# A change to a kernel

A Trainium2 kernel in raw Bass. Each change is traced through the code before it is run; then its result is given, and at the end why.

## The inputs

The reference program's inputs, by name, type and shape:

~~~text
x: float32 [8, 512, 256]
cond_256: float32 [8, 64]
L0_cond_attn_gamma_w: float32 [256, 64]
L0_cond_attn_beta_w: float32 [256, 64]
L0_cond_W_q: float32 [256, 256]
L0_cond_W_k: float32 [256, 256]
L0_cond_W_v: float32 [256, 256]
L0_cond_W_o: float32 [256, 256]
L0_cond_attn_alpha_w: float32 [256, 64]
L0_cond_ffn_gamma_w: float32 [256, 64]
L0_cond_ffn_beta_w: float32 [256, 64]
L0_cond_gate_w: float32 [1024, 256]
L0_cond_hidden_w: float32 [1024, 256]
L0_cond_out_w: float32 [256, 1024]
L0_cond_out_b: float32 [256]
L0_cond_ffn_alpha_w: float32 [256, 64]
L1_cond_weight: float32 [256]
L1_cond_bias: float32 [256]
L1_cond_lin_w: float32 [256, 64]
L1_cond_lin_b: float32 [256]
~~~

## The kernel

This version passes the check below. Parts that the changes do not touch are left out, as marked.

~~~python
from contextlib import ExitStack
import concourse.bass as bass
from concourse import mybir
F32 = mybir.dt.float32
F32R = mybir.dt.float32r
ALU = mybir.AluOpType
ACT = mybir.ActivationFunctionType
AX = mybir.AxisListType
P = 128
B = 8
T = 512
D = 256
KC = D // P
TT = T // P
NH = 16
DH = D // NH
HG = 4
NG = NH // HG
DT = 64
VW = DH + 1
HID = 4 * D
JC = HID // P
EPS_RMS = 1e-6
EPS_LN = 1e-5
SCALE = (NH / D) ** 0.5
UNITS = NG * TT
NU = B * UNITS
DS = T * NH // 2 // P
HT = T // 2
PIECES = 12
PIECE_AT = (1, 3, 4, 5, 6, 7, 8, 9, 11, 12, 16, 18)
LEAD = 6
LEAD_IN = 10
GH_AT = 28
LAG = 2
NE = 2 * B * JC
TAIL = NU - GH_AT
LAST = GH_AT + LAG + NE + 6
SCHEDULE = (("TR", 1, 1), ("FT", 1, -2), ("MT", 1, 0), ("Q", 0, 1), ("V", 0, 1), ("K", 0, 1), ("MT", 2, 0), ("WO", 0, -1),
            ("WO", 1, -1), ("FT", 0, -1), ("MT", 3, 0), ("Q", 1, 1), ("V", 1, 1), ("K", 1, 1), ("MT", 0, 1),
            ("TR", 0, 2))
PRO = [("COEF", 0, 0), ("TR", 0, 0), ("TR", 1, 0), ("Q", 0, 0), ("K", 0, 0), ("Q", 1, 0), ("K", 1, 0), ("V", 0, 0),
       ("V", 1, 0), ("COEF", 1, 0), ("TAB", 0, 0), ("MT", 0, 0), ("TR", 0, 1)]
MOVED = {("FT", 1, B - 2): NU - 3, ("FT", 1, B - 1): NU + 13, ("WO", 0, B - 1): NU + 6, ("WO", 1, B - 1): NU + 7}
MOVED_TO = {n: job for job, n in MOVED.items()}
def job_at(n):
    if n in MOVED_TO:
        return MOVED_TO[n]
    kind, i, d = SCHEDULE[n % UNITS]
    b = n // UNITS + d
    return (kind, i, b) if n >= 0 and 0 <= b < B and (kind, i, b) not in MOVED else None
MIDDLE = {0: (("TR", 1, 1),), 1: (("MT", 1, 0), ("Q", 0, 1)), 3: (("V", 0, 1),), 4: (("K", 0, 1),),
          5: (("MT", 2, 0), ("Q", 1, 1)), 7: (("WO", 0, -1),), 8: (("WO", 1, -1),), 9: (("MT", 3, 0), ("FT", 0, -1)),
          11: (("V", 1, 1),), 12: (("K", 1, 1),), 13: (("MT", 0, 1), ("FT", 1, -1)), 15: (("TR", 0, 2),)}
TURN = {GH_AT: [("K", 1, 2)], GH_AT + 1: [("MT", 0, 2)], GH_AT + 2: [("V", 1, 2)], GH_AT + 6: [("FT", 1, 0)]}
def jobs_at(n):
    if n in TURN:
        return TURN[n]
    if GH_AT <= n < NU:
        b = n // UNITS
        return [(kind, i, b + d) for kind, i, d in MIDDLE.get(n % UNITS, ()) if 0 <= b + d < B]
    return [job_at(n)] if job_at(n) else []
JOB_UNIT = {job: n for n in range(LAST) for job in jobs_at(n)}
JOBS = PRO + list(JOB_UNIT)
JOB_NO = {job: no + 1 for no, job in enumerate(JOBS)}
CH = 4
CHUNKS = TAIL // JC * JC // CH
CHUNK_AT = GH_AT + CH + 1
RING = 5
def chunk_at(n):
    c = (n - CHUNK_AT) // CH
    return c if n >= CHUNK_AT and (n - CHUNK_AT) % CH == 0 and c < CHUNKS else None
def order_at(n):
    jobs = jobs_at(n)
    chunk = [("F", chunk_at(n))] if chunk_at(n) is not None else []
    return [job for job in jobs if job[0] == "MT"] + chunk + [job for job in jobs if job[0] != "MT"]
def late_job(n):
    if GH_AT <= n < NU and n % 2 and order_at(n) and order_at(n)[-1][0] in ("Q", "FT", "TR"):
        return order_at(n)[-1]
    return None
SC = sorted([(CHUNK_AT + CH * c, 0, ("F", c)) for c in range(CHUNKS)]
            + [(GH_AT + LAG + JC * (hf + 1), 0, ("H", hf)) for hf in range(CHUNKS * CH // JC, 2 * B)]
            + [(n, 1, job) for job, n in JOB_UNIT.items() if job[0] == "WO"])
SC_NO = {what: no + 1 for no, (_, _, what) in enumerate(SC)}
def last_part(hf):
    return ("F", (hf + 1) * JC // CH - 1) if (hf + 1) * JC <= CHUNKS * CH else ("H", hf)
def build(nc, dram):
    with ExitStack() as ctx:
        def sb(name, shape, dt=F32):
            return ctx.enter_context(nc.sbuf_tensor(name, shape, dt))
        def ps(name, shape):
            return ctx.enter_context(nc.psum_tensor(name, shape, F32))
        def sem(name):
            return ctx.enter_context(nc.semaphore(name))
# ... lines 95 to 155 left out
        ps_m = ps("ps_m", [P, 2, T])
# ... lines 157 to 161 left out
        stack_d = nc.dram_tensor("stack_scratch", (2, 2, HG, P * T), F32, kind="Internal").ap()
        o_d = nc.dram_tensor("out_scratch", (2, 2, P, T), F32, kind="Internal").ap()
        tab_d = nc.dram_tensor("table_scratch", (4, B, D), F32, kind="Internal").ap()
        r_d = nc.dram_tensor("reciprocal_scratch", (2, P * DS), F32, kind="Internal").ap()
# ... lines 166 to 190 left out
        def writes(b, q):
            return 4 * b + q - 2
        def reads(b, g):
            return b - (g < 2)
        def w_first(w, k):
            return w[:, 0, 2 * P * k:2 * P * (k + 1)].rearrange("p (g i n) -> p g i n", g=2, i=2)
        def w_first_raw(k):
            return w_raw[:, k, 0:2, 0:P].rearrange("p i (g n) -> p g i n", g=2)
        def pair_of(mp):
            if mp < 2 * TT:
                return mp % TT, mp // TT
            return mp // 2, mp % 2
        def maxima_at(n):
            if n < 2:
                return range(LEAD_IN + 3 * n, LEAD_IN + 3 * n + 3)
            if n < GH_AT:
                return range(2 * (n + LEAD), 2 * (n + LEAD) + 2)
            if n < GH_AT + 2:
                first = 2 * (GH_AT + LEAD) + 3 * (n - GH_AT)
                return range(first, first + 3)
            return range(2 * (n + LEAD + 1), min(2 * (n + LEAD + 1) + 2, 2 * NU))
        turn = []
        for n in range(GH_AT):
            maxima = list(maxima_at(n))
            turn += [("S", 2 * n), ("M", maxima[0]), ("S", 2 * n + 1)] + [("M", mp) for mp in maxima[1:]]
        turn_no = {what: no for no, what in enumerate(turn)}
        def in_turn(no):
            return (ps_s, ps_m, ps_x)[no % 3]
        def score_pair(n, j):
            return in_turn(turn_no["S", 2 * n + j]) if n < GH_AT else ps_s
        def max_pair(mp):
            if mp < LEAD_IN:
                return (ps_m, ps_x)[mp % 2]
            return in_turn(turn_no["M", mp]) if mp < 2 * (GH_AT + LEAD) else ps_m
        def last_in(kind, bank):
            return max(i for no, (k, i) in enumerate(turn) if k == kind and in_turn(no) is bank)
        def gh_banks(e):
            return ps_x if e < TAIL else (ps_m, ps_x, ps_s)[(e - TAIL) % 3]
        def g_part(e):
            return gh_banks(e)[:, 0, 0:HT]
        def h_part(e):
            return gh_banks(e)[:, 1, 0:HT]
        def o_read_c(c):
            return on_lo[:, c, :].bitcast(F32)
        def qk_stage(b, q):
            if b > 0:
                return qk_hi[:], qk_lo[:]
            return (a[:, q % 2, :] for a in ((first_hi, first_lo) if q < 2 else (on_hi, on_lo)))
        def stack_direct(queue, g, j, i):
            hi, lo = (a.bitcast(F32) for a in qk_stage(0, g))
            r = 64 * i + 32 * j
            for t, src in enumerate(((hi, lo, hi), (hi, hi, lo))[i]):
                queue.dma_start((qs, ks)[i][t::4, g, j].bitcast(F32), src[r:r + 32]).then_inc(direct_in[g][j], 16)
        def first_max_rows(queue, hl):
            r = 4 * hl + 3
            queue.wait_ge((m_hi_r, m_lo_r)[hl], 1)
            queue.dma_start(qs[r:r + 65:64, 0].rearrange("s j n -> s (j n)").bitcast(F32),
                            m_hl[:, hl, :].bitcast(F32)).then_inc(m_in, 16)
        def store_last(queue, t):
            queue.wait_ge(z_last_r, 3 + t)
            queue.dma_start(dram["out"][B - 1][:, 2 + t, :], xr[:, (B - 1) % 2, 2 + t]).then_inc(out_w[1][(B - 1) % 2], 16)
        def gh_user(e):
            users = [d for d in range(e) if gh_banks(d) is gh_banks(e)]
            return users[-1] if users else None
        block = ctx.enter_context(nc.Block())
        @block.sync
        def _(sp):
# ... lines 258 to 277 left out
            def stack_write(b, q):
                i, c = q % 2, q // 2
                sp.wait_ge(qk_lo_r, 4 * b + q + 1)
                for g in (2 * c, 2 * c + 1):
                    if reads(b, g) > 0:
                        sp.wait_ge(stack_in[g], 32 * reads(b, g))
                rows = stack_d[i, c].rearrange("j (r t n) -> (j r) t n", t=4, n=T)
                hi, lo = qk_stage(b, q)
                for t, src in enumerate(((hi, lo, hi), (hi, hi, lo))[i]):
                    sp.dma_start(rows[:, t, :], src.bitcast(F32)).then_inc(scr_w, 16)
# ... lines 288 to 297 left out
            def max_rows(b, g):
                n = NG * b + g
                for hl, made in ((0, m_hi_r), (1, m_lo_r)):
                    r = 4 * hl + 3
                    sp.wait_ge(made, n + 1)
                    sp.dma_start(qs[r:r + 65:64, g].rearrange("s j n -> s (j n)").bitcast(F32),
                                 m_hl[:, hl, :].bitcast(F32)).then_inc(m_in, 16)
            def o_write(b, g):
                sp.wait_ge(o_r, NG * b + g + 1)
                if b > 0:
                    sp.wait_ge(den_in, 16 * (2 * (b - 1) + g // 2 + 1))
                    sp.wait_ge(oc_in, 16 * (2 * (b - 1) + g // 2 + 1))
                sp.dma_start(o_d[g // 2, g % 2], o_raw[:]).then_inc(o_w, 16)
            def o_read(b, c):
                k = 2 * b + c
                sp.wait_ge(o_w, 16 * (NG * b + 2 * c + 2))
                sp.wait_ge(rec_w, 16 * k)
                sp.dma_start(d_s[:], o_d[c].rearrange("g (i r) (e n) -> (g i) r e n", r=2 * DH, n=DS)[:, DH])\
                  .then_inc(den_in, 16)
                if b > 0:
                    sp.wait_ge(job_full, JOB_NO["WO", 1, b - 1])
                else:
                    sp.wait_ge(scr_w, 48 * 2)
                rows = o_d[c].rearrange("g (i k d) n -> k (g i) d n", i=HG, k=2)
                sp.dma_start(o_read_c(c), rows[0]).then_inc(oc_in, 16)
            def rec_write(b, c):
                k = 2 * b + c
                sp.wait_ge(rec_r, k + 1)
                if b > 0:
                    sp.wait_ge(rec_in, 16 * (k - 1))
                sp.dma_start(r_d[c].rearrange("(p n) -> p n", n=DS), d_s[:]).then_inc(rec_w, 16)
            def rec_read(b, c):
                k = 2 * b + c
                sp.wait_ge(rec_w, 16 * (k + 1))
                sp.wait_ge(olo_r, k)
                sp.dma_start(d_c[:], r_d[c].rearrange("(h r n) -> h r n", r=1, n=T)
                             .broadcast_to([NH // 2, DH, T])).then_inc(rec_in, 16)
# ... lines 335 to 345 left out
            def load_xa(b):
                sp.wait_ge(xhat_r, TT * b)
                sp.dma_start(xa[:], dram["x"][b]).then_inc(xa_in, 16)
            def load_xr(b, h):
                if b < 2:
                    sp.wait_ge(piece_lo, PIECES - 2 if b == 0 else PIECES)
                else:
                    sp.wait_ge(out_w[h][b % 2], 16 * (b // 2))
                sp.dma_start(xr[:, b % 2, 2 * h:2 * h + 2], dram["x"][b][:, 2 * h:2 * h + 2, :]).then_inc(xr_in[h][b % 2], 16)
            def load_tab_a(b):
                if b > 0:
                    sp.wait_ge(bias_r, 2 * b)
                sp.dma_start(tab_a[:], tab_d[0:2, b, :].partition_broadcast(P)).then_inc(tab_a_in, 16)
            def load_tab_b(b):
                if b > 0:
                    sp.wait_ge(z_r, 8 * b)
                sp.dma_start(tab_b[:], tab_d[3, b, :].partition_broadcast(P)).then_inc(tab_b_in, 16)
            def load_tab_f(b):
                if b > 0:
                    sp.wait_ge(sc_r, SC_NO[last_part(2 * b - 1)])
                sp.dma_start(tab_f[:], tab_d[2, b, :].partition_broadcast(P)).then_inc(tab_f_in, 16)
            def swap_halves(b, h):
                hf = 2 * b + h
                sp.wait_ge(n2_lo_r, 2 * (hf + 1))
                if b > 0:
                    sp.wait_ge(gh_full, JC * (hf - 1))
                for r in range(2):
                    sp.dma_start(n2_x[64 * r:64 * r + 64, h].bitcast(F32), n2[64 - 64 * r:128 - 64 * r, h].bitcast(F32))\
                      .then_inc(n2_x_in[h], 16)
            def store(b, h):
                if 2 * b + h == 2 * B - 1:
                    store_last(sp, 0)
                    return
                sp.wait_ge(z_r, 4 * (2 * b + h + 1))
                sp.dma_start(dram["out"][b][:, 2 * h:2 * h + 2, :], xr[:, b % 2, 2 * h:2 * h + 2]).then_inc(out_w[h][b % 2], 16)
# ... lines 381 to 398 left out
            def unit(n):
                b, u = n // UNITS, n % UNITS
                def at(k, d):
                    return u == k and 0 <= b + d < B
                if at(0, 0) and b > 1:
                    stack_read(b, 3)
                if at(0, -1):
                    o_write(b - 1, 3)
                if at(1, -1) and b > 1:
                    o_read(b - 1, 1)
                if at(2, -3):
                    store(b - 3, 1)
                if at(2, -2):
                    load_tab_b(b - 2)
                if late_job(n - 2) and late_job(n - 2)[:2] == ("FT", 1):
                    swap_halves(late_job(n - 2)[2], 1)
                if n > NU and job_at(n - 1) == ("FT", 1, B - 1):
                    swap_halves(B - 1, 1)
                if ("FT", 1, 0) in jobs_at(n - 1):
                    swap_halves(0, 1)
                if at(2, 0):
                    max_rows(b, 1)
                if n == UNITS + 2:
                    o_read(0, 1)
                    stack_read(1, 3)
                if at(3, -1) and b > 1:
                    rec_write(b - 1, 1)
                    rec_read(b - 1, 1)
                if at(3, -1) and b > 1:
# ... lines 428 to 444 left out
                    stack_read(b + 1, 0)
                if at(7, 1) and n >= GH_AT:
                    stack_write(b + 1, 2)
                if at(8, 1):
                    stack_read(b + 1, 1)
                if at(8, 0):
                    o_write(b, 1)
                if at(9, 0) and b > 0:
                    o_read(b, 0)
                if at(10 if n < GH_AT or n >= NU else 11, -1) and JOB_UNIT["FT", 0, b - 1] + 3 > n:
                    swap_halves(b - 1, 0)
                if at(10, 0):
                    max_rows(b, 3)
                if n == 10:
                    o_read(0, 0)
                if at(11, 0) and b > 0:
                    rec_write(b, 0)
                    rec_read(b, 0)
                if at(11, 1) and n < GH_AT:
                    stack_write(b + 1, 2)
                if at(12, -2):
                    store(b - 2, 0)
                if at(12, 0):
                    o_write(b, 2)
                if n == 13:
                    rec_write(0, 0)
                    rec_read(0, 0)
                if at(13, 0):
                    load_xr(b, 0)
                if at(13, 1):
                    stack_write(b + 1, 3)
                if at(14, 1):
                    max_rows(b + 1, 0)
                if at(14 if b > 1 else 15, 1):
                    stack_read(b + 1, 2)
                if at(15, 3):
                    load_xa(b + 3)
                if at(15, 0):
                    load_tab_a(b)
# ... lines 484 to 494 left out
        def _(pool):
# ... lines 496 to 506 left out
            def root(out, var, eps, made):
                roots[0] += 1
                pool.tensor_scalar(out, var, eps, None, ALU.add).then_inc(eps_r, 1)
                pool.wait_ge(eps_r, roots[0])
                pool.tensor_tensor(out, out, minus_half[:, 0:out.shape[1]], ALU.pow).then_inc(made, 1)
            def root1(b):
                pool.wait_ge(sq1, TT * (b + 1))
                if b > 1:
                    pool.wait_ge(xhat_r, TT * (b - 1))
                root(rstd1[:, b % 2], ss1[:, b % 2], EPS_RMS, rstd1_r)
            def n_low(b, k):
                pool.wait_ge(yn_r, 2 * b + k + 1)
                if b > 0:
                    pool.wait_ge(job_full, JOB_NO["V", 1, b - 1])
                pool.tensor_tensor(n_lo[:, k, :], y_n[:, k, :], n_hi[:, k, :].bitcast(F32), ALU.subtract)\
                    .then_inc(n_lo_r, 1)
# ... lines 523 to 530 left out
            def split_piece(w):
                pool.wait_ge(piece_in[w % 4], 32 * (w // 4 + 1) if w < 8 else 80)
                if w < 8:
                    cols = slice(T * (w % 2), T * (w % 2) + T)
                    hi, lo = gh_hi[:, w // 2, cols], gh_lo[:, w // 2, cols]
                else:
                    rows = slice(2 * (w - 8), 2 * (w - 8) + 2)
                    hi, lo = (a[:, rows].rearrange("p j n -> p (j n)") for a in (ow_hi, ow_lo))
                pool.tensor_copy(hi, piece[:, w % 4]).then_inc(piece_hi, 1)
                pool.wait_ge(piece_hi, w + 1)
                pool.tensor_tensor(lo, piece[:, w % 4], hi.bitcast(F32), ALU.subtract).then_inc(piece_lo, 1)
            def a_low(e):
                pool.wait_ge(a_hi_r, e + 1)
                if e >= RING:
                    pool.wait_ge(f_done, e - RING + 1)
                pool.tensor_tensor(a_lo[:, e % RING, :], act_y[:, e % 2, :], a_hi[:, e % RING, :].bitcast(F32), ALU.subtract)\
                    .then_inc(a_lo_r, 1)
            def o_norm(b, c):
                k = 2 * b + c
                pool.wait_ge(oc_in, 16 * (k + 1))
                pool.wait_ge(rec_in, 16 * (k + 1))
                pool.tensor_tensor(d_c[:], o_read_c(c), d_c[:], ALU.mult).then_inc(omul_r, 1)
            def o_low(b, c):
                pool.wait_ge(ohi_r, 2 * b + c + 1)
                pool.tensor_tensor(on_lo[:, c, :], d_c[:], on_hi[:, c, :].bitcast(F32), ALU.subtract).then_inc(olo_r, 1)
            def add_to_x(what):
                hf = {"F": what[1] * CH // JC, "H": what[1]}.get(what[0])
                b, h = (what[2], what[1]) if what[0] == "WO" else (hf // 2, hf % 2)
                pool.wait_ge(sc_r, SC_NO[what])
                if what[0] == "WO":
                    pool.wait_ge(xr_in[h][b % 2], 16 * (b // 2 + 1))
# ... lines 562 to 565 left out
            def root2(b, h):
                pool.wait_ge(sq2, 2 * (2 * b + h + 1))
                root(rstd2[:, h], ss2[:, h], EPS_RMS, rstd2_r)
# ... lines 569 to 577 left out
            def add_bias(b, h):
                hf = 2 * b + h
                pool.wait_ge(fx_r, 2 * (hf + 1))
                pool.wait_ge(tab_a_in, 16 * (b + 1))
                xs = xr[:, b % 2, 2 * h:2 * h + 2]
                pool.tensor_tensor(xs, xs, tab_a[:, 1:2, :].broadcast_to([P, 2, D]), ALU.add).then_inc(bias_r, 1)
            def n2_low(b, h):
                hf = 2 * b + h
                for k in range(KC):
                    pool.wait_ge(yf_r, 2 * hf + k + 1)
                    pool.tensor_tensor(n2_lo[:, h, k, :], y_f[:, k, :], n2_hi[:, h, k, :].bitcast(F32), ALU.subtract)\
                        .then_inc(n2_lo_r, 1)
            def moments(b, h):
                hf = 2 * b + h
                pool.wait_ge(mv_r, 2 * (hf + 1))
                pool.tensor_scalar(centre[:], mv[:, :, 0], -1.0, None, ALU.mult).then_inc(centre_r, 1)
                root(rstd3[:], mv[:, :, 1], EPS_LN, rstd3_r)
            def normalise(b, h):
                hf = 2 * b + h
                pool.wait_ge(centre_r, hf + 1)
                pool.wait_ge(rstd3_r, hf + 1)
                for t in range(2):
                    xs = xr[:, b % 2, 2 * h + t]
                    pool.tensor_scalar(xs, xs, centre[:, t:t + 1], rstd3[:, t:t + 1], ALU.add, ALU.mult).then_inc(z_r, 1)
            def weigh(b, h):
# ... lines 603 to 610 left out
                if hf == 2 * B - 2:
                    pool.wait_ge(a_tail_r, NE - TAIL)
                pool.tensor_tensor(xs, xs, tab_b[:].unsqueeze(1).broadcast_to([P, 2, D]), ALU.add).then_inc(z_r, 1)
            for i, made in enumerate((rstd_first_r, rstd1_r)):
# ... lines 615 to 630 left out
            def unit(n):
                b, u = n // UNITS, n % UNITS
                e = n - GH_AT - 1
                def at(k, d):
                    return u == k and 0 <= b + d < B
                if at(0, 1):
                    n_low(b + 1, 0)
                if at(1, 1):
                    n_low(b + 1, 1)
                if ("FT", 1, 0) in jobs_at(n - 1):
                    n2_low(0, 1)
                if at(5 if b == 1 else 4, -1):
                    o_norm(b - 1, 1)
                if at(10, -1) and n < GH_AT:
                    n2_low(b - 1, 0)
                if at(11, -2):
                    moments(b - 2, 0)
                    normalise(b - 2, 0)
                if at(10, 2):
                    root1(b + 2)
                if at(12, -1) and n < NU:
                    norm2(b - 1, 1)
                if at(15 if b == 0 else 13, 0):
                    o_norm(b, 0)
                if chunk_at(n - 1) is not None:
                    add_to_x(("F", chunk_at(n - 1)))
                if 0 <= e < TAIL:
                    a_low(e)
                if n in PIECE_AT:
                    split_piece(PIECE_AT.index(n))
                if late_job(n - 1) and late_job(n - 1)[0] == "FT":
                    n2_low(late_job(n - 1)[2], late_job(n - 1)[1])
                if at(1, -3) and b - 3 < B - 1:
                    moments(b - 3, 1)
                    normalise(b - 3, 1)
                    weigh(b - 3, 1)
                if at(1, 0) and b > 0:
                    v_copy(b, 3)
                if at(6 if b == 1 else 5, -1):
                    o_low(b - 1, 1)
                if at(6, -2) and n >= NU:
                    add_to_x(("H", 2 * (b - 2)))
                if at(7, -1) and n < NU:
                    add_to_x(("WO", 0, b - 1))
                if at(8, -1) and n < NU:
                    norm2(b - 1, 0)
                    add_to_x(("WO", 1, b - 1))
                if n == NU + 7:
                    root2(B - 1, 0)
# ... lines 680 to 699 left out
        def _(act):
# ... lines 701 to 705 left out
            def square(x, out, made, unread):
                squared[0] += 1
                if squared[0] > 1:
                    act.wait_ge(sq1, sum_sq[0])
                    act.wait_ge(sq2, sum_sq[1])
                act.activation(unread, x, ACT.Square, scale=1.0 / DH, accum_out=out).then_inc(made, 1)
                sum_sq[0 if made is sq1 else 1] += 1
# ... lines 713 to 723 left out
            def square2(b, h, t):
                if t == 0:
                    act.wait_ge(x_add, SC_NO["WO", h, b])
                    if b > 0:
                        act.wait_ge(rstd2_r, 2 * (b - 1) + h + 1)
                square(xr[:, b % 2, 2 * h + t], ss2[:, h, t:t + 1], sq2, junk)
            def norm2(h):
                hf = 2 * (B - 1) + h
                act.wait_ge(rstd2_r, hf + 1)
                act.wait_ge(n2_lo_r, 2 * hf)
                for t in range(2):
                    act.activation(fx[:, t, :], xr[:, (B - 1) % 2, 2 * h + t], ACT.Copy, scale=rstd2[:, h, t:t + 1])\
                       .then_inc(fx_r, 1)
# ... lines 737 to 744 left out
            def y_high(b, k, bank):
                act.wait_ge(job_full, JOB_NO["TR", k, b])
                act.activation(n_hi[:, k, :], bank, ACT.Identity, scale=coef[:, 0, k, b:b + 1], bias=coef[:, 1, k, b:b + 1])\
                    .then_inc(n_hi_r, 1)
            def qk_high(b, q, bank):
                act.wait_ge(job_full, JOB_NO["QK"[q % 2], q // 2, b])
                if b > 0:
                    act.wait_ge(scr_w, 48 * writes(b, q))
                hi, _ = qk_stage(b, q)
                act.activation(hi, bank, ACT.Copy).then_inc(qk_hi_r, 1)
            def v_evac(b, w, bank):
                act.wait_ge(job_full, JOB_NO["V", w, b])
                if b > 0:
                    act.wait_ge(v_c, NG * b)
                act.activation(v_st[:, 2 * w:2 * w + 2].rearrange("p t n -> p (t n)"), bank, ACT.Copy).then_inc(v_st_r, 1)
            def max_high(b, g, bank):
                n = NG * b + g
                act.wait_ge(job_full, JOB_NO["MT", g, b])
                if n > 0:
                    act.wait_ge(m_in, 32 * n)
                act.activation(m_hl[:, 0, :], bank[0:2 * HG * 2, 0:P], ACT.Copy, scale=-1.0).then_inc(m_hi_r, 1)
            def yf_high(b, h):
                hf = 2 * b + h
                act.wait_ge(job_full, JOB_NO["FT", h, b])
                if hf > 1:
                    act.wait_ge(gh_full, JC * (hf - 1))
# ... lines 771 to 791 left out
            def o_evac(b, g):
                n = NG * b + g
                act.wait_ge(av_done, TT * (n + 1))
                if n > 0:
                    act.wait_ge(o_w, 16 * n)
                act.activation(o_raw[:], ps_o[:], ACT.Copy).then_inc(o_r, 1)
            def o_high(b, c):
                act.wait_ge(omul_r, 2 * b + c + 1)
                if b > 0:
                    act.wait_ge(job_full, JOB_NO["WO", 1, b - 1])
                elif c == 0:
                    act.wait_ge(scr_w, 48 * 2)
                act.activation(on_hi[:, c, :], d_c[:], ACT.Copy).then_inc(ohi_r, 1)
            def tanh(e):
                act.wait_ge(gh_full, e + 1)
                if 2 <= e < TAIL + 2:
                    act.wait_ge(a_lo_r, e - 1)
                elif e >= TAIL + 2:
                    act.wait_ge(a_tail_r, e - 1 - TAIL)
                act.activation(act_y[:, e % 2, :], g_part(e), ACT.Tanh, scale=0.5).then_inc(t_r, 1)
            def a_high(e):
                act.wait_ge(y_r, e + 1)
                if e >= RING:
                    act.wait_ge(f_done, e - RING + 1)
                act.activation(a_hi[:, e % RING, :], act_y[:, e % 2, :], ACT.Copy).then_inc(a_hi_r, 1)
            def evac(job, n):
                kind, i, b = job
                if kind == "TR":
                    y_high(b, i, ps_j[:])
                elif kind in "QK":
                    qk_high(b, 2 * i + "QK".index(kind), ps_j[:])
                elif kind == "V":
                    v_evac(b, i, ps_j[:])
                elif kind == "MT":
                    max_high(b, i, ps_j)
                elif kind == "FT":
                    yf_high(b, i)
# ... lines 829 to 871 left out
                def at(k, d):
                    return u == k and 0 <= b + d < B
# ... lines 874 to 927 left out
        def _(dve):
            def w_low(n, low, high, src):
                dve.wait_ge(w_hi_r, n)
                dve.tensor_tensor(low, src, high.bitcast(F32), ALU.subtract).then_inc(w_lo_r, 1)
            def qk_low(b, q, bank):
                dve.wait_ge(qk_hi_r, 4 * b + q + 1)
                hi, lo = qk_stage(b, q)
                dve.tensor_tensor(lo, bank, hi.bitcast(F32), ALU.subtract).then_inc(qk_lo_r, 1)
            def y_copy(b, k, bank):
                dve.wait_ge(n_hi_r, 2 * b + k + 1)
                dve.tensor_scalar(y_n[:, k, :], bank, coef[:, 0, k, b:b + 1], coef[:, 1, k, b:b + 1], ALU.mult, ALU.add)\
                   .then_inc(yn_r, 1)
            def yf_copy(b, h):
                hf = 2 * b + h
                if hf == 0:
                    dve.wait_ge(coef_r, 2)
                dve.wait_ge(n2_hi_r, 2 * (hf + 1))
                for k in range(KC):
                    dve.tensor_scalar(y_f[:, k, :], ps_j[:, k * HT:(k + 1) * HT], coef[:, 2, k, b:b + 1],
                                      coef[:, 3, k, b:b + 1], ALU.mult, ALU.add).then_inc(yf_r, 1)
            def n2_low(h):
                hf = 2 * (B - 1) + h
                for k in range(KC):
                    dve.wait_ge(yf_r, 2 * hf + k + 1)
                    dve.tensor_tensor(n2_lo[:, h, k, :], y_f[:, k, :], n2_hi[:, h, k, :].bitcast(F32), ALU.subtract)\
                       .then_inc(n2_lo_r, 1)
            def add_to_x(h):
                b = B - 1
                dve.wait_ge(sc_r, SC_NO["WO", h, b])
                dve.wait_ge(xr_in[h][b % 2], 16 * (b // 2 + 1))
                xs = xr[:, b % 2, 2 * h:2 * h + 2]
                dve.tensor_tensor(xs, xs, sc[:], ALU.add).then_inc(x_add, 1)
            def max_low(b, g, bank):
                n = NG * b + g
                dve.wait_ge(m_hi_r, n + 1)
                dve.scalar_tensor_tensor(out=m_hl[:, 1, :], in0=bank[0:2 * HG * 2, 0:P], scalar=-1.0,
                                         in1=m_hl[:, 0, :].bitcast(F32), op0=ALU.mult, op1=ALU.subtract)\
                   .then_inc(m_lo_r, 1)
            def reduce_max(mp):
                n, h = pair_of(mp)
                group, qt = n // TT, n % TT
                dve.wait_ge(mx_full, mp + 1)
                if qt == 0 and h == 0 and group >= 2:
                    dve.wait_ge(job_full, JOB_NO["MT", (group - 2) % NG, (group - 2) // NG])
                dve.tensor_reduce(mx[:, group % 2, :, h, qt], max_pair(mp)[:], AX.X, ALU.max).then_inc(mx_red, 1)
            def scale(what):
                no = SC_NO[what]
                if no > 1:
                    dve.wait_ge(x_add, no - 1)
                if what[0] in "FH":
                    step = {"F": CH, "H": JC}[what[0]]
                    end = step * (what[1] + 1)
                    dve.wait_ge(f_done, end)
                    dve.wait_ge(tab_f_in, 16 * ((end - 1) // (2 * JC) + 1))
                    dve.tensor_tensor(sc[:], ps_f, tab_f[:].unsqueeze(1).broadcast_to([P, 2, D]),
                                      ALU.mult).then_inc(sc_r, 1)
                else:
                    dve.wait_ge(job_full, JOB_NO[what])
                    dve.wait_ge(tab_a_in, 16 * (what[2] + 1))
                    dve.tensor_tensor(sc[:], ps_j[:].rearrange("p (t n) -> p t n", t=2),
                                      tab_a[:, 0:1, :].broadcast_to([P, 2, D]), ALU.mult).then_inc(sc_r, 1)
            def o_recip(b, c):
                dve.wait_ge(den_in, 16 * (2 * b + c + 1))
                dve.reciprocal(d_s[:], d_s[:]).then_inc(rec_r, 1)
            def statistics(b, h):
                hf = 2 * b + h
                dve.wait_ge(x_add, SC_NO[last_part(hf)])
                if hf > 0:
                    dve.wait_ge(rstd3_r, hf)
                for t in range(2):
                    dve.bn_stats(st[:, t, :], xr[:, b % 2, 2 * h + t]).then_inc(stat_r, 1)
                for t in range(2):
                    dve.wait_ge(stat_r, 2 * hf + t + 1)
                    dve.bn_aggr(mv[:, t, :], st[:, t, :]).then_inc(mv_r, 1)
            def gate(e):
                dve.wait_ge(t_r, e + 1)
                y = act_y[:, e % 2, :]
                dve.scalar_tensor_tensor(out=y, in0=y, scalar=1.0, in1=g_part(e), op0=ALU.add, op1=ALU.mult).then_inc(s_r, 1)
                dve.wait_ge(s_r, e + 1)
                dve.tensor_tensor(y, h_part(e), y, ALU.mult).then_inc(y_r, 1)
            def a_low(e):
                dve.wait_ge(a_hi_r, e + 1)
                dve.wait_ge(f_done, e - RING + 1)
                dve.tensor_tensor(a_lo[:, e % RING, :], act_y[:, e % 2, :], a_hi[:, e % RING, :].bitcast(F32), ALU.subtract)\
                   .then_inc(a_tail_r, 1)
# ... lines 1013 to 1046 left out
            for mp in range(LEAD_IN):
                if mp == 2 * TT:
                    max_low(0, 0, ps_j)
                reduce_max(mp)
            def evac(job, n):
                kind, i, b = job
                if kind == "TR":
                    y_copy(b, i, ps_j[:])
                elif kind in "QK":
                    qk_low(b, 2 * i + "QK".index(kind), ps_j[:])
                elif kind == "MT":
                    max_low(b, i, ps_j)
                elif kind == "WO":
                    scale(job)
                    if b == B - 1:
                        add_to_x(i)
                elif kind == "FT":
                    yf_copy(b, i)
                    if n >= NU:
                        n2_low(i)
            def unit(n):
                b, u = n // UNITS, n % UNITS
                e = n - GH_AT
                def at(k, d):
                    return u == k and 0 <= b + d < B
                for m, mp in enumerate(maxima_at(n)):
                    reduce_max(mp)
                    if mp == LEAD_IN:
                        evac(("TR", 0, 1), n)
                    if m == 0 and late_job(n - 1):
                        evac(late_job(n - 1), n)
                if late_job(n - 1) and not maxima_at(n):
                    evac(late_job(n - 1), n)
                if at(6, -2) and n >= NU:
                    scale(("H", 2 * (b - 2)))
                if at(14, -2) and n >= NU:
                    scale(("H", 2 * (b - 2) + 1))
                if 0 <= e < TAIL:
                    gate(e)
                if at(10, -2):
                    statistics(b - 2, 0)
                if at(0, -3) and b - 3 < B - 1:
                    statistics(b - 3, 1)
                for what in order_at(n) if n < NU else []:
                    if what[0] == "F":
                        scale(what)
                    elif what != late_job(n):
                        evac(what, n)
                if at(3 if b == 1 else 2, -1):
                    o_recip(b - 1, 1)
                if at(12 if b == 0 else 11, 0):
                    o_recip(b, 0)
                if TAIL <= e - 1 < NE:
                    a_low(e - 1)
                if TAIL <= e < NE:
                    gate(e)
                if job_at(n) and n >= NU:
                    evac(job_at(n), n)
            for n in range(LAST):
                unit(n)
            last_norm()
        @block.tensor
        def _(pe):
            W, WO, N, O = (w_hi, w_lo), (wo_hi, wo_lo), (n_hi, n_lo), (on_hi, on_lo)
            GH, N2, OW, A = (gh_hi, gh_lo), (n2, n2_x), (ow_hi, ow_lo), (a_hi, a_lo)
            PARTS = ((0, 0), (1, 0), (0, 1))
            W_FIRST = [w[:, 0, 0:KC * 2 * P].rearrange("p (k g n) -> p k g n", k=KC, g=2) for w in (gh_hi, gh_lo)]
            def job_evacuated(job):
                kind, i, b = job[0], job[1], job[-1]
                if kind == "TR":
                    pe.wait_ge(yn_r, 2 * b + i + 1)
                elif kind in "QK":
                    pe.wait_ge(qk_lo_r, 4 * b + 2 * i + "QK".index(kind) + 1)
                elif kind == "V":
                    pe.wait_ge(v_st_r, 2 * b + i + 1)
                elif kind == "MT":
                    pe.wait_ge(m_lo_r, NG * b + i + 1)
                elif kind in ("WO", "F"):
                    pe.wait_ge(sc_r, SC_NO[job])
                elif kind == "FT":
                    pe.wait_ge(yf_r, 2 * (2 * b + i + 1))
            def split_product(out, lhs, rhs):
                steps = [(a, c, k) for k in range(KC) for a, c in PARTS]
                for n, (a, c, k) in enumerate(steps):
                    mm = pe.matmul(out, lhs(a, k), rhs(c, k), start=(n == 0), stop=(n == len(steps) - 1))
                return mm
            def transposes(b, k, bank):
                pe.wait_ge(xhat_r, TT * (b + 1))
                for t in range(TT):
                    mm = pe.transpose(bank[:, t * P:(t + 1) * P], nx[:, k, t, :], ident[:])
                mm.then_inc(job_full, 1)
            def project_qk(b, q, bank):
                i, c = q % 2, q // 2
                pe.wait_ge(n_lo_r, 2 * (b + 1))
                split_product(bank, lambda a, k: W[a][:, k, i, c * P:(c + 1) * P], lambda a, k: N[a][:, k, :])\
                    .then_inc(job_full, 1)
            def project_v(b, w, bank):
                pe.wait_ge(n_lo_r, 2 * (b + 1))
                for t in (2 * w, 2 * w + 1):
                    mm = split_product(bank[:, D * (t % 2):D * (t % 2 + 1)],
                                       lambda a, k: N[a][:, k, t * P:(t + 1) * P], lambda a, k: W[a][:, k, 2, :])
                mm.then_inc(job_full, 1)
            def project_o(b, w):
                pe.wait_ge(olo_r, 2 * (b + 1))
                for t in (2 * w, 2 * w + 1):
                    mm = split_product(ps_j[:, D * (t % 2):D * (t % 2 + 1)],
                                       lambda a, k: O[a][:, k, t * P:(t + 1) * P], lambda a, k: WO[a][:, k, :])
                mm.then_inc(job_full, 1)
            def max_transpose(b, g, bank):
                pe.wait_ge(mx_red, 2 * TT * (NG * b + g + 1))
                pe.transpose(bank[0:2 * HG * 2, 0:P], mx[:, g % 2].rearrange("p s j t -> p (s j t)"), ident[:])\
                  .then_inc(job_full, 1)
            def ffn_transposes(b, h):
                pe.wait_ge(fx_r, 2 * (2 * b + h + 1))
                for k in range(KC):
                    for t in range(2):
                        mm = pe.transpose(ps_j[:, k * HT + t * P:k * HT + (t + 1) * P], fx[:, t, k * P:(k + 1) * P], ident[:])
                mm.then_inc(job_full, 1)
            def wait_turn(kind, i):
                no = turn_no[kind, i] - 3
                if no >= 0 and turn[no][0] == "S":
                    pe.wait_ge(p_r, turn[no][1] + 1)
                elif no >= 0:
                    pe.wait_ge(mx_red, turn[no][1] + 1)
                else:
                    pe.wait_ge(mx_red, LEAD_IN + no + 1)
            def max_scores(mp):
                n, j = pair_of(mp)
                b, g, qt = n // UNITS, n // TT % NG, n % TT
                if mp == 0:
                    pe.wait_ge(row_pads, 32)
                if b == 0 and g < 2:
                    if qt == 0:
                        pe.wait_ge(direct_in[g][j], 96)
                elif qt == 0 and j == 0:
                    pe.wait_ge(stack_in[g], 32 * reads(b + 1, g))
                if 2 <= mp < LEAD_IN:
                    pe.wait_ge(mx_red, mp - 1)
                elif LEAD_IN <= mp < 2 * (GH_AT + LEAD):
                    wait_turn("M", mp)
                elif mp >= 2 * (GH_AT + LEAD):
                    pe.wait_ge(mx_red, mp)
                for s in range(2):
                    r = 64 * s
                    mm = pe.matmul(max_pair(mp)[:, s, :], qs[r:r + 64, g, j, qt * P:(qt + 1) * P], ks[r:r + 64, g, j, :],
                                   start=True, stop=True)
                mm.then_inc(mx_full, 1)
            def scores(n, j):
                b, g, kb = n // UNITS, n // TT % NG, n % TT
                if kb == 0 and j == 0:
                    pe.wait_ge(m_in, 32 * (NG * b + g + 1))
                if n + j == 0:
                    pe.wait_ge(v_st_r, 2)
                elif n < GH_AT:
                    wait_turn("S", 2 * n + j)
                elif n >= GH_AT:
                    pe.wait_ge(p_r, 2 * n + j)
                if n == GH_AT and j == 0:
                    pe.wait_ge(mx_red, last_in("M", ps_s) + 1)
                for s in range(2):
                    r = 64 * s
                    mm = pe.matmul(score_pair(n, j)[:, s, :], ks[r:r + 64, g, j, kb * P:(kb + 1) * P], qs[r:r + 64, g, j, :],
                                   start=True, stop=True)
                mm.then_inc(s_full, 1)
            def attend(n):
                group, g, kb = n // TT, n // TT % NG, n % TT
                pe.wait_ge(p_r, 2 * (n + 1))
                if kb == 0:
                    pe.wait_ge(v_c, group + (1 if g == NG - 1 else 2))
                    if group > 0:
                        pe.wait_ge(o_r, group)
                    if chunk_at(n + 1) is not None:
                        pe.wait_ge(sc_r, SC_NO["F", chunk_at(n + 1)])
                for i in range(HG):
                    at = ((g * TT + kb) * HG + i) * VW
                    mm = pe.matmul(ps_o[32 * i:32 * i + 32, :], v[:, at:at + 32], prob[:, n % 3, i, :],
                                   start=(kb == 0), stop=(kb == TT - 1), skip_group_check=True)
                mm.then_inc(av_done, 1)
            def gate_hidden(e):
                hf, j, bank = e // JC, e % JC, gh_banks(e)
                h = hf % 2
                if gh_user(e) is not None:
                    pe.wait_ge(y_r, gh_user(e) + 1)
                if j == 0:
                    pe.wait_ge(n2_lo_r, 2 * (hf + 1))
                if e == 0:
                    pe.wait_ge(piece_lo, PIECES)
                    pe.wait_ge(mx_red, 2 * (GH_AT + LEAD))
                if e == TAIL:
                    pe.wait_ge(p_r, 2 * NU)
                    pe.wait_ge(mx_red, 2 * NU)
                for m in range(12):
                    x, k, (a, c) = m // 6, m // 3 % 2, PARTS[m % 3]
                    if m == 6 and j == 0:
                        pe.wait_ge(n2_x_in[h], 32 * (hf // 2 + 1))
                    for r in range(2):
                        rows = slice(64 * r, 64 * r + 64)
                        mm = pe.matmul(bank[:, r, 0:HT], GH[a][rows, 2 * k + (r ^ x), j * P:(j + 1) * P],
                                       N2[x][rows, h, c, k, :], start=(m == 0), stop=(m == 11))
                mm.then_inc(gh_full, 1)
            def project_out(e, out, first, end):
                j = e % JC
                if e < TAIL:
                    pe.wait_ge(a_lo_r, e + 1)
                else:
                    pe.wait_ge(a_tail_r, e - TAIL + 1)
                for t in range(2):
                    for m, (a, c) in enumerate(PARTS):
                        mm = pe.matmul(out[:, t, :], A[a][:, e % RING, t * P:(t + 1) * P], OW[c][:, j, :],
                                       start=(first and m == 0 and t == 0), stop=(end and m == 2), skip_group_check=True)
                mm.then_inc(f_done, 1)
            def project_chunk(c):
                pe.wait_ge(o_r, (CHUNK_AT + CH * c) // TT)
                for e in range(CH * c, CH * c + CH):
                    project_out(e, ps_f, e == CH * c, e == CH * c + CH - 1)
            def project_tail(e):
# ... lines 1263 to 1268 left out
                project_out(e, ps_f, j == 0, j == JC - 1)
            def run(job):
                kind, i, b = job
                if kind == "TR":
# ... lines 1273 to 1290 left out
            def warm_up(times):
                for _ in range(times):
                    pe.matmul(ps_m[:, 0, 0:P], ident[:], ident[:], start=True, stop=True)
# ... lines 1294 to 1342 left out
            pe.wait_ge(consts, 7)
            last = [("TR", 0, 1)]
            def job(what):
                if what:
                    job_evacuated(last[0])
                    run(what)
                    last[0] = what
            def early_unit(n):
                maxima = maxima_at(n)
                scores(n, 0)
                max_scores(maxima[0])
                if n == 0:
                    job_evacuated(("MT", 0, 0))
                    transposes(1, 0, ps_j)
                else:
                    attend(n - 1)
                scores(n, 1)
                for mp in maxima[1:]:
                    max_scores(mp)
                job(job_at(n))
            def middle_unit(n):
                maxima = maxima_at(n)
                scores(n, 0)
                for mp in maxima[:1]:
                    max_scores(mp)
                gate_hidden(n - GH_AT)
                scores(n, 1)
                for mp in maxima[1:]:
                    max_scores(mp)
                for what in order_at(n):
                    if what[0] == "F":
                        project_chunk(what[1])
                    else:
                        job(what)
                if n % 2 == 0 and n > GH_AT:
                    attend(n - 2)
                if n % 2 == 0 or n == NU - 1:
                    attend(n - 1)
            def tail_units(n):
                e = n - GH_AT
                for d in range(2):
                    if e + d < NE:
                        gate_hidden(e + d)
                if n == NU:
                    attend(n - 1)
                job(job_at(n))
                for d in range(CHUNKS * CH if n == NU else e - 2, e):
                    if d < NE:
                        project_tail(d)
                job(job_at(n + 1))
            for n in range(GH_AT):
                early_unit(n)
# ... lines 1395 to 1398 left out
_TRANSPOSED = {
# ... lines 1400 to 1404 left out
_PLAIN = {"lin_b": "L1_cond_lin_b", "l1_w": "L1_cond_weight", "l1_b": "L1_cond_bias", "out_b": "L0_cond_out_b"}
def kernel(**inputs):
# ... lines 1407 to 1415 left out
    dram = {k[3:]: nc.dram_tensor(k, a.shape, mybir.dt.from_np(a.dtype), kind="ExternalInput").ap()
            for k, a in arrays.items()}
    dram["out"] = nc.dram_tensor("out_y", (B, P, TT, D), F32, kind="ExternalOutput").ap()
# ... lines 1419 to 1422 left out
~~~

## The check

Each version is built for the chip and then run in the instruction-level simulator with its race detector on. The run must end, and the outputs must be finite and agree with the reference within bounds. A version can fail by a data race, a semaphore race, a deadlock, NaN or inf, wrong values, a read of memory that it has not written, or a refusal by the build. The simulator fills memory that was never written with NaN and refuses most reads of bytes that still belong to an earlier tile. The race detector takes semaphore waits and drains, with what follows from them, as order. Queue order serves between TensorE's matmuls and transposes, except in the row-tile case below; on another engine it does not order a compute instruction's write after an earlier compute instruction's read, whatever the distance. It also counts as data races, when nothing orders them, two engines on one PSUM bank and 32-partition quadrant, reads included; two matmuls from different row tiles of one tiling mode into one bank and quadrant; and two Pool instructions in which different Q7 cores both read or both write the same 16 partitions, the cores being counted from each operand's start partition. A wait on an engine's compute instruction covers its earlier compute instructions. Most reads of SBUF or PSUM bytes last written under another tensor's name are refused, padding included.

## Change 1, to the kernel above

~~~diff
--- before.py
+++ after.py
@@ -52,7 +52,9 @@
 MIDDLE = {0: (("TR", 1, 1),), 1: (("MT", 1, 0), ("Q", 0, 1)), 3: (("V", 0, 1),), 4: (("K", 0, 1),),
           5: (("MT", 2, 0), ("Q", 1, 1)), 7: (("WO", 0, -1),), 8: (("WO", 1, -1),), 9: (("MT", 3, 0), ("FT", 0, -1)),
           11: (("V", 1, 1),), 12: (("K", 1, 1),), 13: (("MT", 0, 1), ("FT", 1, -1)), 15: (("TR", 0, 2),)}
-TURN = {GH_AT: [("K", 1, 2)], GH_AT + 1: [("MT", 0, 2)], GH_AT + 2: [("V", 1, 2)], GH_AT + 6: [("FT", 1, 0)]}
+TURN = {GH_AT: [("V", 1, 2)], GH_AT + 1: [("FT", 1, 0), ("MT", 0, 2)], GH_AT + 2: [("K", 1, 2)]}
+MORE = GH_AT - 4
+EARLY_MAX = 2 * (GH_AT + LEAD + 1)
 def jobs_at(n):
     if n in TURN:
         return TURN[n]
@@ -73,10 +75,10 @@
 def order_at(n):
     jobs = jobs_at(n)
     chunk = [("F", chunk_at(n))] if chunk_at(n) is not None else []
-    return [job for job in jobs if job[0] == "MT"] + chunk + [job for job in jobs if job[0] != "MT"]
+    return [job for job in jobs if job[0] != "MT"] + chunk + [job for job in jobs if job[0] == "MT"]
 def late_job(n):
-    if GH_AT <= n < NU and n % 2 and order_at(n) and order_at(n)[-1][0] in ("Q", "FT", "TR"):
-        return order_at(n)[-1]
+    if GH_AT <= n < NU and n % 2 and jobs_at(n) and jobs_at(n)[0][0] == "TR":
+        return jobs_at(n)[0]
     return None
 SC = sorted([(CHUNK_AT + CH * c, 0, ("F", c)) for c in range(CHUNKS)]
             + [(GH_AT + LAG + JC * (hf + 1), 0, ("H", hf)) for hf in range(CHUNKS * CH // JC, 2 * B)]
@@ -203,10 +205,10 @@
         def maxima_at(n):
             if n < 2:
                 return range(LEAD_IN + 3 * n, LEAD_IN + 3 * n + 3)
-            if n < GH_AT:
+            if n < MORE:
                 return range(2 * (n + LEAD), 2 * (n + LEAD) + 2)
-            if n < GH_AT + 2:
-                first = 2 * (GH_AT + LEAD) + 3 * (n - GH_AT)
+            if n < MORE + 2:
+                first = 2 * (MORE + LEAD) + 3 * (n - MORE)
                 return range(first, first + 3)
             return range(2 * (n + LEAD + 1), min(2 * (n + LEAD + 1) + 2, 2 * NU))
         turn = []
@@ -221,7 +223,7 @@
         def max_pair(mp):
             if mp < LEAD_IN:
                 return (ps_m, ps_x)[mp % 2]
-            return in_turn(turn_no["M", mp]) if mp < 2 * (GH_AT + LEAD) else ps_m
+            return in_turn(turn_no["M", mp]) if mp < EARLY_MAX else ps_m
         def last_in(kind, bank):
             return max(i for no, (k, i) in enumerate(turn) if k == kind and in_turn(no) is bank)
         def gh_banks(e):
@@ -410,12 +412,9 @@
                     store(b - 3, 1)
                 if at(2, -2):
                     load_tab_b(b - 2)
-                if late_job(n - 2) and late_job(n - 2)[:2] == ("FT", 1):
-                    swap_halves(late_job(n - 2)[2], 1)
-                if n > NU and job_at(n - 1) == ("FT", 1, B - 1):
-                    swap_halves(B - 1, 1)
-                if ("FT", 1, 0) in jobs_at(n - 1):
-                    swap_halves(0, 1)
+                for job in jobs_at(n - 1):
+                    if job[:2] == ("FT", 1):
+                        swap_halves(job[2], 1)
                 if at(2, 0):
                     max_rows(b, 1)
                 if n == UNITS + 2:
@@ -451,7 +450,7 @@
                     o_write(b, 1)
                 if at(9, 0) and b > 0:
                     o_read(b, 0)
-                if at(10 if n < GH_AT or n >= NU else 11, -1) and JOB_UNIT["FT", 0, b - 1] + 3 > n:
+                if at(10, -1):
                     swap_halves(b - 1, 0)
                 if at(10, 0):
                     max_rows(b, 3)
@@ -471,7 +470,7 @@
                     rec_read(0, 0)
                 if at(13, 0):
                     load_xr(b, 0)
-                if at(13, 1):
+                if at(15 if b == 1 else 13, 1):
                     stack_write(b + 1, 3)
                 if at(14, 1):
                     max_rows(b + 1, 0)
@@ -637,11 +636,12 @@
                     n_low(b + 1, 0)
                 if at(1, 1):
                     n_low(b + 1, 1)
-                if ("FT", 1, 0) in jobs_at(n - 1):
-                    n2_low(0, 1)
+                for job in jobs_at(n - 1) if n < NU else []:
+                    if job[:2] == ("FT", 1):
+                        n2_low(job[2], 1)
                 if at(5 if b == 1 else 4, -1):
                     o_norm(b - 1, 1)
-                if at(10, -1) and n < GH_AT:
+                if at(10, -1) and n < NU:
                     n2_low(b - 1, 0)
                 if at(11, -2):
                     moments(b - 2, 0)
@@ -658,8 +658,6 @@
                     a_low(e)
                 if n in PIECE_AT:
                     split_piece(PIECE_AT.index(n))
-                if late_job(n - 1) and late_job(n - 1)[0] == "FT":
-                    n2_low(late_job(n - 1)[2], late_job(n - 1)[1])
                 if at(1, -3) and b - 3 < B - 1:
                     moments(b - 3, 1)
                     normalise(b - 3, 1)
@@ -1075,13 +1073,15 @@
                         evac(("TR", 0, 1), n)
                     if m == 0 and late_job(n - 1):
                         evac(late_job(n - 1), n)
-                if late_job(n - 1) and not maxima_at(n):
-                    evac(late_job(n - 1), n)
+                    if m == 0 and n == GH_AT + 1:
+                        evac(("FT", 1, 0), n)
+                    if m == 0 and 0 <= e < TAIL:
+                        gate(e)
                 if at(6, -2) and n >= NU:
                     scale(("H", 2 * (b - 2)))
                 if at(14, -2) and n >= NU:
                     scale(("H", 2 * (b - 2) + 1))
-                if 0 <= e < TAIL:
+                if 0 <= e < TAIL and not maxima_at(n):
                     gate(e)
                 if at(10, -2):
                     statistics(b - 2, 0)
@@ -1090,7 +1090,7 @@
                 for what in order_at(n) if n < NU else []:
                     if what[0] == "F":
                         scale(what)
-                    elif what != late_job(n):
+                    elif what not in (late_job(n), ("FT", 1, 0)):
                         evac(what, n)
                 if at(3 if b == 1 else 2, -1):
                     o_recip(b - 1, 1)
@@ -1182,9 +1182,9 @@
                     pe.wait_ge(stack_in[g], 32 * reads(b + 1, g))
                 if 2 <= mp < LEAD_IN:
                     pe.wait_ge(mx_red, mp - 1)
-                elif LEAD_IN <= mp < 2 * (GH_AT + LEAD):
+                elif LEAD_IN <= mp < EARLY_MAX:
                     wait_turn("M", mp)
-                elif mp >= 2 * (GH_AT + LEAD):
+                elif mp >= EARLY_MAX:
                     pe.wait_ge(mx_red, mp)
                 for s in range(2):
                     r = 64 * s
@@ -1231,7 +1231,7 @@
                     pe.wait_ge(n2_lo_r, 2 * (hf + 1))
                 if e == 0:
                     pe.wait_ge(piece_lo, PIECES)
-                    pe.wait_ge(mx_red, 2 * (GH_AT + LEAD))
+                    pe.wait_ge(mx_red, EARLY_MAX)
                 if e == TAIL:
                     pe.wait_ge(p_r, 2 * NU)
                     pe.wait_ge(mx_red, 2 * NU)
@@ -1367,12 +1367,14 @@
                     max_scores(mp)
                 gate_hidden(n - GH_AT)
                 scores(n, 1)
+                if n == GH_AT + 1:
+                    job(("FT", 1, 0))
                 for mp in maxima[1:]:
                     max_scores(mp)
                 for what in order_at(n):
                     if what[0] == "F":
                         project_chunk(what[1])
-                    else:
+                    elif what != ("FT", 1, 0):
                         job(what)
                 if n % 2 == 0 and n > GH_AT:
                     attend(n - 2)
~~~

### Trace

1. Hunks in order.
- TURN becomes unit 28 `("V", 1, 2)`, unit 29 `("FT", 1, 0), ("MT", 0, 2)`, unit 30 `("K", 1, 2)`. New constants: MORE = 24, EARLY_MAX = 70. MIDDLE is unchanged.
- `order_at` now lists the non-MT jobs, then the chunk, then MT. `late_job` keeps only TR.
- `maxima_at`/`max_pair`: the two three-pair units move to 24 and 25, and the in-turn banks last up to pair 69 (ps_s, ps_m, ps_x).
- SP: `swap_halves` follows `jobs_at(n - 1)`, half 0 always goes at u = 10, and `stack_write(b + 1, 3)` moves to u = 15 for b = 1.
- Pool: the `n2_low` positions change, and the late FT form is removed.
- DVE: the gate goes after the first maximum, FT(1,0) is evacuated in unit 29, and the late fallback without maxima is removed.
- PE: the EARLY_MAX waits, and FT(1,0) runs between `scores(29, 1)` and the second maximum.

2. Maxima. Units 0 and 1 give 10..12 and 13..15. Unit 2 gives 16, 17 and unit 23 gives 58, 59. Unit 24 gives 60..62 and unit 25 gives 63..65. Unit 26 gives 2*(26+7) = 66, 67, unit 27 gives 68, 69, and unit 28 gives 70, 71. There is no gap or repeat. `turn` covers n < 28, so "M" runs to 69 and `turn_no["M", 69]` exists, which agrees with EARLY_MAX = 70.

3. Does pair 70 in ps_m overwrite an unread score or maximum? PE issues `scores(28, 0)` first, with `pe.wait_ge(p_r, 2 * n + j)`, which is 56 and so covers every in-turn score. `pe.wait_ge(mx_red, mp)` then needs 70 reductions, which are all the earlier ones. `gate_hidden(0)` on ps_x waits for mx_red 70 as well. These banks are ordered.

4. Does the moved gate block the second maximum? In unit 28 DVE does `reduce_max(70)`, `gate(0)`, `reduce_max(71)`. PE does scores, max 70, `gate_hidden(0)`, scores, max 71. Max 71 waits for mx_red 71, which `reduce_max(70)` gives before the gate. The gate needs only gh_full 1 through `tanh`. The printed lines show no cycle. ACT's `unit` is left out.

5. Unit 29. `jobs_at(29)` is FT then MT, and PE runs FT(1,0) explicitly before `order_at`, where FT is skipped and MT follows. DVE evacuates FT after its first maximum and MT later in the `order_at` loop. The job numbers rise in that same order, so this pair is consistent.

6. Job numbers against execution order elsewhere. `JOB_UNIT = {job: n for n in range(LAST) for job in jobs_at(n)}` and `JOB_NO = {job: no + 1 ...}` number the jobs in `jobs_at` order, not in `order_at` order. MIDDLE entry 1 is `(("MT", 1, 0), ("Q", 0, 1))`, with MT first. Before the change `order_at` also put MT first, so the two agreed. Do they still?

7. Unit 33 (b = 2, u = 1) is the first unit past TURN with two jobs: 31 has none, and 32 has only TR(1,3). `jobs_at(33)` = MT(1,2), Q(0,3). Call MT's number k; Q's is then k + 1. `order_at(33)` = Q(0,3), F(0), MT(1,2), because `chunk_at(33)` = 0. All k - 1 earlier jobs have incremented job_full before this, in matching order.

8. PE in unit 33. `job(("Q", 0, 3))` waits for the evacuation of TR(1,3), then runs the projection, whose last matmul does `.then_inc(job_full, 1)`. job_full is now k. `project_chunk(0)` follows and does not touch job_full. Then `job(("MT", 1, 2))` calls `job_evacuated(last[0])` with last = Q(0,3): `pe.wait_ge(qk_lo_r, 4 * b + 2 * i + "QK".index(kind) + 1)`, which is 13.

9. Who gives qk_lo_r 13? DVE's `qk_low(3, 0)`, which first waits `dve.wait_ge(qk_hi_r, 4 * b + q + 1)` = 13. That comes from ACT's `qk_high(3, 0)`, which begins with `act.wait_ge(job_full, JOB_NO["QK"[q % 2], q // 2, b])`, that is k + 1. With job_full at k this does not pass. The only next increment is the one in `max_transpose(2, 1)`, queued on PE behind the wait for qk_lo_r 13. PE waits on DVE, DVE on ACT, and ACT on PE.

10. Could the left-out ACT `unit` order break the cycle? If ACT takes Q first, it stands in `qk_high` at k + 1. If it takes MT first, `max_high` waits only for k, so it passes early on Q's product in ps_j, and then `qk_high` still stands at k + 1. DVE goes by `order_at` and so stands in `qk_low`. Either order leaves job_full at k. The body of `run` is left out, but the increments are in the printed helpers, and `job` evacuates before it runs.

11. Could another job raise job_full? All job_full increments printed are PE's and in program order, so nothing behind the blocked wait can reach it. `project_chunk(0)` may itself wait on f_done or a_lo_r work, but finishing it does not help.

12. The same mismatch stands in MIDDLE entries 5 (MT, Q), 9 (MT, FT) and 13 (MT, FT), so it is not a single slip at unit 33. For FT, `yf_high` waits for `JOB_NO["FT", h, b]`, which needs MT first, while PE's MT waits for yf_r.

13. Remaining places, briefly. Pool's `n2_low(0, 1)` at unit 30 follows FT at 29, and SP's `swap_halves(0, 1)` is queued after the same unit. K(1,2) at unit 30 comes before `stack_write(2, 3)`, which is now at unit 31 (u = 15, b = 1). TR late jobs at units n % 16 = 15 come alone, so dropping the fallback matters only where `maxima_at` is empty, near unit 121 and later. The next odd TR there is at unit 127, with d = 2 out of range. None of these fails before unit 33 on the printed lines.

14. Weighing. The circular wait at unit 33 is certain on every schedule: PE needs qk_lo_r 13, while its source needs a job_full count that only PE's following transpose can give. No earlier data race was found on the printed lines, and an early `max_high` would read a completed product, not a concurrent one. The forecast is that the run stops in a deadlock.

Verdict before the run: it deadlocks (chance of passing: 3 in 100).

### Result

The version deadlocked.

~~~text
DeadlockException: Deadlock detected!
simulate(): machine quiescent with 6 timeline(s) still parked — deadlock:
  Core 0: DVE waits for ACT, ACT waits for PE, PE waits for DVE.
  Core 0: DVE is stuck at I-4750 (TensorTensor, kernel.py:933): qk_hi_r (Sem136) is 12 and must be >= 13. ACT I-2683 (Activation, kernel.py:752) would add 1, but comes 1 instruction after I-2682, where ACT is stuck; 19 more instructions would add to it.
  Core 0: ACT is stuck at I-2682 (EventSemaphore, just before kernel.py:752): job_full (Sem167) is 43 and must be >= 44. PE I-7340 (Matmult, kernel.py:1157) would add 1, but comes 1 instruction after I-7339, where PE is stuck; 87 more instructions would add to it.
  Core 0: PE is stuck at I-7339 (EventSemaphore, just before kernel.py:1157): qk_lo_r (Sem137) is 12 and must be >= 13. DVE I-4750 (TensorTensor, kernel.py:933) would add 1, but DVE is stuck at it; 19 more instructions would add to it.
  Core 0: PL is stuck at I-1238 (EventSemaphore, just before kernel.py:564): sc_r (Sem168) is 2 and must be >= 3. DVE I-4754 (TensorTensor, kernel.py:980) would add 1, but comes 2 instructions after I-4750, where DVE is stuck; 41 more instructions would add to it.
  Core 0: SP is stuck at I-335 (DMACopy, kernel.py:305): m_lo_r (Sem152) is 9 and must be >= 10. DVE I-4756 (TensorScalarPtr, kernel.py:961) would add 1, but comes 3 instructions after I-4750, where DVE is stuck; 22 more instructions would add to it.
~~~

## Trying a fix

Step 9 found this cycle: qk_lo_r 12 of 13, qk_hi_r 12 of 13, job_full 43 of 44. `jobs_at` must list jobs in PE's order, so MIDDLE entries 1, 5, 9 and 13 need MT last. SP stands beyond its m_hi_r 10 wait: ACT took MT first, so renumbering alone would not suffice.

~~~diff
--- before.py
+++ after.py
@@ -50,7 +50,7 @@
     b = n // UNITS + d
     return (kind, i, b) if n >= 0 and 0 <= b < B and (kind, i, b) not in MOVED else None
-MIDDLE = {0: (("TR", 1, 1),), 1: (("MT", 1, 0), ("Q", 0, 1)), 3: (("V", 0, 1),), 4: (("K", 0, 1),),
-          5: (("MT", 2, 0), ("Q", 1, 1)), 7: (("WO", 0, -1),), 8: (("WO", 1, -1),), 9: (("MT", 3, 0), ("FT", 0, -1)),
-          11: (("V", 1, 1),), 12: (("K", 1, 1),), 13: (("MT", 0, 1), ("FT", 1, -1)), 15: (("TR", 0, 2),)}
+MIDDLE = {0: (("TR", 1, 1),), 1: (("Q", 0, 1), ("MT", 1, 0)), 3: (("V", 0, 1),), 4: (("K", 0, 1),),
+          5: (("Q", 1, 1), ("MT", 2, 0)), 7: (("WO", 0, -1),), 8: (("WO", 1, -1),), 9: (("FT", 0, -1), ("MT", 3, 0)),
+          11: (("V", 1, 1),), 12: (("K", 1, 1),), 13: (("FT", 1, -1), ("MT", 0, 1)), 15: (("TR", 0, 2),)}
 TURN = {GH_AT: [("V", 1, 2)], GH_AT + 1: [("FT", 1, 0), ("MT", 0, 2)], GH_AT + 2: [("K", 1, 2)]}
 MORE = GH_AT - 4
~~~

In unit 33 Q now has number 43 and MT 44, as PE and DVE take them. ACT likely walks `jobs_at`, since unit 29 passed with FT before MT, and then follows too. PE had passed `project_chunk(0)`, so o_r 8 and a_lo_r 4 do not need the MT evacuation. The remaining risk is a left-out ACT position around FT in units 41 and 45, or an exposed race on `y_f` or `fx`. A pass is more likely than not. Chance of passing: 71 in 100.

The patched version passed the check.

The pass confirms that listing MT last in the four `MIDDLE` entries cures the fault; the patched version was not run on a chip. It adds no wait and gives up no part of the change. That ACT walks `jobs_at` was a guess at its left-out `unit`, which the pass agrees with but does not show. The printed lines show no other entry to mend. Entries 5, 9 and 13 were not tried separately.

## Why change 1 failed

The rule is in the code: a count threshold names a job only if the numbering and the issue order match. `JOB_NO` numbers jobs as `jobs_at` lists them, while PE issues them as `order_at` does. In the first kernel both put MT first, which protected these lines. A chip would hang too (not run): the Trainium skill, in "Debugging Trainium Hangs", names an unsatisfiable set of semaphore waits as a cause.

The trace in hindsight. Steps 6 to 9 decided it, and they hold. Step 7 is false in "31 has none": unit 31 has u = 15, b = 1, so `MIDDLE` gives TR(0,3). It is a single job, so unit 33 stays the first past `TURN` with two. Step 11 is false in "may itself wait on f_done": `project_chunk(0)` waits for o_r 8 and for a_lo_r, and only increments f_done. Step 10 could not see ACT's left-out `unit` but covered both orders; SP's place in the message points to MT first. The entries 5, 9 and 13 named in step 12 are reordered in the patched version.

To carry over. When a change reorders the jobs an engine issues, check that the list from which their semaphore thresholds are numbered has the same order in every unit with two or more jobs.
